# A change to a kernel

A Trainium2 kernel in raw Bass. Each change is traced through the code before it is run; then its result is given, and at the end why.

## The inputs

The reference program's inputs, by name, type and shape:

~~~text
x: float32 [16, 112, 256]
ctx_1024: float32 [16, 375, 256]
L0_attn_wq: float32 [256, 64]
L0_attn_bq: float32 [64]
L0_attn_wk: float32 [256, 64]
L0_attn_bk: float32 [64]
L0_attn_wv: float32 [256, 64]
L0_attn_bv: float32 [64]
L0_attn_wo: float32 [64, 256]
L0_attn_bo: float32 [256]
L0_xattn_Wqkv: float32 [256, 768]
L0_xattn_bqkv: float32 [768]
L0_xattn_Wqkv_aux: float32 [256, 768]
L0_xattn_bqkv_aux: float32 [768]
L0_xattn_Wo: float32 [256, 256]
L0_xattn_bo: float32 [256]
L0_xattn_g: float32 [16]
L0_ffn_W_exp: float32 [256, 1024]
L0_ffn_b_exp: float32 [1024]
L0_ffn_up_weights: float32 [10, 512, 2, 2]
L0_ffn_up_bias: float32 [1024]
L0_ffn_down_weights: float32 [10, 512, 2, 2]
L0_ffn_W_con: float32 [1024, 256]
L0_ffn_b_con: float32 [256]
L0_ffn_down_bias: float32 [256]
L1_attn_qkv_w: float32 [768, 256]
L1_attn_out_w: float32 [256, 256]
L1_xattn_W_q: float32 [256, 256]
L1_xattn_W_kv: float32 [256, 512]
L1_ffn_w_gate: float32 [704, 256]
L1_ffn_w_up: float32 [704, 256]
L1_ffn_w_down: float32 [256, 704]
~~~

## The kernel

This version passes the check below. Parts that the changes do not touch are left out, as marked.

~~~python
from contextlib import ExitStack
import concourse.bass as bass
from concourse import mybir
F32 = mybir.dt.float32
BF16 = mybir.dt.bfloat16
I32 = mybir.dt.int32
ACT = mybir.ActivationFunctionType
ALU = mybir.AluOpType
AX = mybir.AxisListType
B, T, D = 16, 112, 256
TC, KT = 375, 125
NK = TC // KT
KD = D // 128
G = 4
NG = B // G
H, HD = 16, 16
HS = 64
HID = 1024
NHT = HID // 128
FF = 704
BLK = 16
# ... lines 22 to 25 left out
CHB = -(-3 * FF * D // 128 // BLK // NCH)
EXPONENT = 0x7F800000
# ... lines 28 to 34 stand in the diff
    def __call__(self, name):
# ... lines 36 to 38 left out
def bcast(ap, dim, n):
    shape = list(ap.shape)
    shape.insert(dim, n)
    return ap.unsqueeze(dim).broadcast_to(shape)
def build(nc, a, c, out):
    with ExitStack() as ctx:
        def sb(name, shape, dt=F32):
            return ctx.enter_context(nc.sbuf_tensor(name, shape, dt))
# ... lines 47 to 49 left out
        PS = ps("PS", [128, 4, 512])
        PT = ps("PT", [128, 2, 512])
        PO = ps("PO", [128, 2, 512])
        X = sb("X", [T, B, D])
        ident = sb("ident", [128, 128])
        identb = sb("identb", [T, T], BF16)
        causal = sb("causal", [T, T])
        causalb = sb("causalb", [T, T], BF16)
        headsum = sb("headsum", [128, 128])
        rope = sb("rope", [T, 2, HD])
        a_wqk = sb("a_wqk", [128, KD, 2, HS])
# ... lines 61 to 66 stand in the diff
        x_wa = sb("x_wa", [128, KD, 2 * D])
        x_wo = sb("x_wo", [128, KD, D])
        x_bqk = sb("x_bqk", [128, 2, KD])
# ... lines 70 to 73 left out
        x_g = sb("x_g", [KT, H])
        x_gate = sb("x_gate", [KT, 2, H])
        pmask = sb("pmask", [128, 8])
        x_kb = sb("x_kb", [128, 2, KD, 2])
        x_qb = sb("x_qb", [128, KD, 2])
        f_up = sb("f_up", [128, KD, HID])
        f_turned = sb("f_turned", [128, KD, HID])
# ... lines 81 to 87 left out
        ln_less = sb("ln_less", [T, 2])
        f_down = sb("f_down", [128, NHT, D])
# ... lines 90 to 98 left out
        m_wgu = (f_up[:, :, 0:FF], f_down[:].rearrange("p t d -> p (t d)")[:, 0:KD * FF].rearrange("p (k n) -> p k n", k=KD))
# ... lines 100 to 102 left out
        stats = sb("stats", [T, G, 6])
# ... lines 104 to 109 stand in the diff
        tick_g = sb("tick_g", [1, 5])
        eps_ln = sb("eps_ln", [128, 1])
        eps_rms = sb("eps_rms", [128, 1])
        qT = sb("qT", [128, KD, 4 * T])
        kT = sb("kT", [128, KD, T + TC])
# ... lines 115 to 119 left out
        negmax = sb("negmax", [T, H, 2])
        sums = sb("sums", [T, 2, 2, H])
        rden = sb("rden", [T, 2, H])
# ... lines 123 to 126 left out
        big = sb("big", [128, 9232])
# ... lines 128 to 134 left out
        def ln_vector(v, n, src, w, nb, dst=None):
            ln_measure(v, n, src, w, nb)
            ln_apply(v, n, src, w, nb, dst)
        def ln_measure(v, n, src, w, nb=1):
# ... lines 139 to 146 left out
        def ln_apply(v, n, src, w, nb=1, dst=None):
# ... lines 148 to 151 left out
            last.then_inc(s("ln_xn"), 1)
        def ln_scalar(act, n, w, nb):
            act.wait_ge(s("ln_meanvar"), w + NORMS[n])
            act.activation(logvar[:, 0:nb], meanvar[:, 0:nb, 1], ACT.Ln,
                           bias=eps_ln[0:T, :]).then_inc(s("ln_logvar"), 1)
            act.wait_ge(s("ln_logvar"), w + NORMS[n])
            act.activation(rstd[:, 0:nb], logvar[:, 0:nb], ACT.Exp,
                           scale=-0.5).then_inc(s("ln_rstd"), 1)
# ... lines 160 to 299 stand in the diff
                sp.wait_ge(s(read), b * each + at)
                sp.dma_start(ctxn[:], ctx_tiles[b + 1]).then_inc(s("ctx"), 16)
        def rounds(engine, body):
# ... lines 303 to 310 left out
        NB2 = NK + 1
# ... lines 312 to 320 left out
        rd2 = sums[:].rearrange("p a b h -> p (a b h)")[:, 0:16].rearrange("p (e w r) -> p e w r", e=2, w=2)
        F0, F1 = PT[:, 0, :], PT[:, 1, :]
        def has(b):
            return not isinstance(b, int) or 0 <= b < B
# ... lines 325 to 333 stand in the diff
            for r in range(B - 1, B + 2):
                body(r, r % 2)
        def halves(i):
            return ((0, 1), (2, 3)) if i % 2 == 0 else ((2, 3), (0, 1))
        def p2_tensor(pe):
# ... lines 339 to 393 left out
            def maxima(b, m):
                for e in range(2):
                    last = pe.transpose(F1[:, e * T:(e + 1) * T], nm2[:, m, e, :, :].rearrange("p r x -> p (r x)"), ident[0:T, 0:T])
                last.then_inc(s("x_nt"), 1)
            def turned(b, m):
                at_least(pe, "x_oev", b * 2 + (m + 1))
                for j in range(4):
                    last = pe.transpose((F0, F1)[m][0:T, j * 128:(j + 1) * 128], oT2[:, m, j, :], ident[:])
                last.then_inc(s("x_tr"), 1)
# ... lines 403 to 409 left out
            def body(r, par):
# ... lines 411 to 490 left out
                if has(r - 2):
# ... lines 492 to 495 left out
                    for k in range(KD):
# ... lines 497 to 503 stand in the diff
                if not has(r - 1):
# ... lines 505 to 507 left out
                act.activation(prob2[:, e, g:g + 2, :, :].rearrange("p r c q -> p r (c q)"), PS[0:KT, g:g + 2, 0:NB2 * T],
                               ACT.Exp).then_inc(s("x_probs"), 1)
            def sums_out(b, m):
                act.wait_ge(s("x_pv"), b * 4 + (2 * m + 2))
                act.activation(oT2[:, m, :, :].rearrange("p j t -> p (j t)"), PO[:, 0, 0:4 * T], ACT.Copy).then_inc(s("x_oev"), 1)
            def queries_keys(b, par, m):
                act.wait_ge(s("x_qk"), b * 2 + (m + 1))
                for e in range(2):
                    last = act.activation(qe[par][:, m, e, :], PH[:, 0:T], ACT.Identity,
                                          scale=pmask[:, 2 + e:3 + e], bias=x_qb[:, m, e:e + 1])
# ... lines 518 to 527 left out
            def body(r, par):
# ... lines 529 to 541 left out
                if has(r - 3):
                    act.activation(xnall[0:T, r - 3, :], X[:, r - 3, :], ACT.Identity, scale=rstd[:, 0:1],
                                   bias=ln_less[:, 1:2]).then_inc(s("ln_xn"), 1)
# ... lines 545 to 548 left out
                if has(r + 1):
                    for f in range(2):
                        act.wait_ge(s("x_ctr"), r * 2 + (f + 3))
                        act.activation(ctxT[:, f, :], (F0, F1)[f][:, 0:TC], ACT.Copy).then_inc(s("x_ctxT"), 1)
                exponentials(r, 6)
                if has(r + 1):
                    queries_keys(r + 1, 1 - par, 0)
# ... lines 556 to 567 stand in the diff
                if not has(r):
                    return
                v.wait_ge(s("x_unit"), r * NU + (i + 1))
                for part, (lo, hi) in enumerate(((0, T), (T, T + TC))):
                    last = v.tensor_reduce(nm2[:, m, e, g:g + 2, 16 * (1 - e) + part], PS[0:T, g:g + 2, lo:hi], AX.X,
                                           ALU.max, negate=True)
                last.then_inc(s("x_max"), 1)
            def shifted(b, par, m):
                v.wait_ge(s("x_nt"), b * 2 + (m + 1))
                q = qe[par][:, m, :, :].rearrange("p e t -> p (e t)")
                v.tensor_tensor(q, F1[:, 0:2 * T], q, ALU.add).then_inc(s("x_qm"), 1)
# ... lines 579 to 589 left out
            def body(r, par):
# ... lines 591 to 626 left out
                if has(r - 2):
                    v.wait_ge(s("x_op"), r - 1)
                    v.wait_ge(s("x_xb"), r - 1)
                    v.tensor_tensor(X[:, r - 2, :], PH[0:T, 0:D], X[:, r - 2, :], ALU.add).then_inc(s("x_x"), 1)
                    v.wait_ge(s("x_x"), r - 1)
                    v.memset(tick_v[:, 1:2], 0.0)
                    if has(r - 3):
# ... lines 634 to 642 stand in the diff
            for w in range(2):
                for m in range(KD):
# ... lines 645 to 657 stand in the diff
            fold.load(0)
# ... lines 659 to 669 stand in the diff
            for i in range(B, NF):
                fold.stage(i)
        def p3_tensor(pe):
            pe.wait_ge(s("f_ready"), 1)
            def inputs(g):
                pe.wait_ge(s("f_xs"), g + 1)
                for k in range(KD):
                    for j in range(G):
                        last = pe.transpose(PT[:, k, j * T:(j + 1) * T], xn[:, j, k * 128:(k + 1) * 128],
                                            ident[0:T, 0:T])
                last.then_inc(s("f_tr"), 1)
# ... lines 681 to 734 left out
            def turned(g):
                v.wait_ge(s("f_tr"), g + 2)
                v.tensor_copy(xnT[:], PT[:, :, 0:G * T]).then_inc(s("f_xnT"), 1)
# ... lines 738 to 796 left out
            def weighted(vals):
                for m in range(KD):
                    for e in range(2):
                        j = 2 * m + e
                        for g in range(4):
                            last = pe.matmul(SUM4[32 * g:32 * g + HD + 1, j * T:(j + 1) * T], vals[0:T, NK, 8 * m + 2 * g + e, :],
                                             prob4[:, g, j, :], start=True, stop=True)
                last.then_inc(s("r_pv"), 1)
            def turned():
                for j in range(4):
                    last = pe.transpose(TURN4[0:T, j * 128:(j + 1) * 128], oT4[:, j * T:(j + 1) * T], ident[:])
                last.then_inc(s("r_tr"), 1)
# ... lines 809 to 964 left out
        BANK_A, BANK_B = PT[:, 0, :], PT[:, 1, :]
        STEPS5 = ((0, 1), (2, 3), (4, 5))
        def p5_tensor(pe):
            def scores(q, k, j):
                for at, n in enumerate(STEPS5[j]):
                    m, t = n // NK, n % NK
                    for r in range(4):
                        rows = slice(32 * r, 32 * r + 32)
                        last = pe.matmul(PS[0:KT, r, at * 2 * T:(at + 1) * 2 * T], k[rows, m, T + t * KT:T + (t + 1) * KT],
                                         q[rows, m, :, :].rearrange("p e t -> p (e t)"), start=True, stop=True)
                last.then_inc(s("c_scores"), 1)
            def weighted(v, j):
                for n in STEPS5[j]:
                    m, t = n // NK, n % NK
                    for g in range(2):
                        for c in range(4):
                            at = (2 * m + g) * T
                            h = 4 * g + c
                            last = pe.matmul(PO[32 * c:32 * c + HD + 1, 0, at:at + T], v[:, t, 8 * m + h, :],
                                             prob5[:, n, h // 2, h % 2 * T:(h % 2 + 1) * T],
                                             start=n == 0 and g == 0, stop=t == NK - 1, skip_group_check=True)
                last.then_inc(s("c_pv"), 1)
# ... lines 987 to 1000 left out
            def turned(r):
                pe.wait_ge(s("c_oT"), r - 1)
                for g in range(4):
                    last = pe.transpose(PO[0:T, 0, g * 128:(g + 1) * 128], oT5[:, g * T:(g + 1) * T], ident[:])
                last.then_inc(s("c_back"), 1)
# ... lines 1006 to 1155 left out
            def body(b, q, first=False):
                if not first:
                    gp.wait_ge(s("c_xtr"), b)
                    take_wait(gp)
                gp.tensor_copy(xn[:, 0, :], xnall[0:T, b, :]).then_inc(s("c_xs"), 1)
                for m in range(KD):
                    gp.wait_ge(s("c_q"), b * 2 + (m + 1))
                    gp.tensor_tensor(q[:, m, :, :], bcast(qT[:, m, 0:T], 1, 2), bcast(pmask[:, 2:4], 2, T),
                                     ALU.mult).then_inc(s("c_qm"), 1)
# ... lines 1165 to 1235 left out
            def body(b, ahead=True):
                gate(b + 1)
                up(b + 1, 0)
                turn(b)
                up(b + 1, 1)
                if ahead:
                    tokens(b + 2)
                down(b)
# ... lines 1244 to 1267 left out
            def body(b, ahead=True):
                gate(b + 1)
                turn(b)
                if ahead:
                    act.wait_ge(s("m_u"), b * 2 + 4)
                    tokens(b + 2)
# ... lines 1274 to 1324 left out
        raw_r = big[:, 0:8 * D].rearrange("p (m d) -> p m d", m=8)
# ... lines 1326 to 1329 left out
        swork = [big[:, 4096 + i * CHB * BLK:4096 + (i + 1) * CHB * BLK] for i in range(2)]
        class Fold:
            def __init__(self, gp):
                self.gp, self.done = gp, 0
# ... lines 1334 to 1340 stand in the diff
                self.done += 1
# ... lines 1342 to 1379 left out
            def column(self):
                gp = self.gp
                gp.wait_ge(s("ld_col"), 16 * (NHT + 4))
                for k in range(3):
                    old, new = (f_col, f_hb) if k % 2 == 0 else (f_hb, f_col)
                    pairs = [(lo, lo | 1 << k) for lo in range(NHT) if not lo >> k & 1]
                    for q, ab in enumerate(pairs):
                        for r in range(2):
                            for col in range(2):
                                co = f_high[:, k, q, 2 * r + col:2 * r + col + 1]
                                self.step((new, f_colp)[col][:, ab[r]:ab[r] + 1], old[:, ab[col]:ab[col] + 1], co, ALU.mult)
                    self.settle()
                    self.step(new[:], new[:], f_colp[:], ALU.add)
                    self.settle()
# ... lines 1394 to 1411 stand in the diff
            for t in range(NHT):
                for k in range(KD):
                    last = pe.transpose(PS[:, t // 2, (t % 2) * D + k * 128:(t % 2) * D + (k + 1) * 128],
                                        f_turned[:, k, t * 128:(t + 1) * 128], ident[:])
            last.then_inc(s("f_back"), 1)
        def back_scalar(act):
            act.wait_ge(s("f_back"), 1)
            act.activation(f_down[:].rearrange("p t d -> p (t d)"), PS[:].rearrange("p b n -> p (b n)"),
                           ACT.Copy).then_inc(s("f_ready"), 1)
        def setup_loads_1(sp):
            sp.dma_start(f_down[:], a["L0_ffn_W_con"].rearrange("(t p) n -> p t n", p=128)).then_inc(s("ld_con"), 16)
# ... lines 1423 to 1439 left out
        def loads_3(sp):
# ... lines 1441 to 1443 left out
            gate, up = a["L1_ffn_w_gate"], a["L1_ffn_w_up"]
            for dst, src in ((gu[:, 0:n // 128, :], gate[0:n].rearrange("(t p) d -> p t d", p=128)),
                             (gu[0:FF - n, n // 128, :], gate[n:FF]),
                             (gu[FF - n:128, n // 128, :], up[0:n + 128 - FF]),
# ... lines 1448 to 1460 stand in the diff
            pe.wait_ge(s("c_x"), B)
            for k in range(KD):
# ... lines 1463 to 1468 left out
                if k == 0:
                    for t in range(NTD):
                        n = min(128, FF - t * 128)
                        for m in range(2):
                            dst = (PT[0:n, t // 2, :] if t < 4 else PO[0:n, 0, :])[:, (t % 2) * D + m * 128:(t % 2) * D + (m + 1) * 128]
# ... lines 1474 to 1483 left out
        def p6_weights_vector(v):
            v.wait_ge(s("m_wtr"), 2)
            v.tensor_copy(m_wd[:, 0:4, :], PT[:].rearrange("p b (t n) -> p (b t) n", n=D))
# ... lines 1487 to 1494 stand in the diff
            last.then_inc(s("r_wcopy"), 1)
            v.wait_ge(s("r_wcopy"), 1)
            v.wait_ge(s("ld_r"), 64)
            v.tensor_copy(c_wk[:], raw_kv[:].rearrange("p k (n e) -> p k n e", e=2)[:, :, :, 0])
            v.tensor_copy(c_wv[:], raw_kv[:].rearrange("p k (n e) -> p k n e", e=2)[:, :, :, 1]).then_inc(s("w_done"), 1)
            v.memset(m_flat[:, 3 * FF * D // 128:], 0.0).then_inc(s("w_done"), 1)
        PH = PO[:, 1, :]
        Xg = X[:].rearrange("p (g j) d -> p g j d", j=G)
# ... lines 1503 to 1510 stand in the diff
        NCONST, NW = 5, 10
        block = ctx.enter_context(nc.Block())
        @block.sync
        def _(sp):
# ... lines 1515 to 1528 stand in the diff
                for i in range(2):
                    sp.dma_start(x_bqk[:, i, :], a["L0_xattn_bqkv"][i * D:(i + 1) * D].rearrange("(m p) -> p m", p=128)).then_inc(s("ld_w"), 16)
                sp.dma_start(x_bka[:], a["L0_xattn_bqkv_aux"][D:2 * D].rearrange("(m p) -> p m", p=128)).then_inc(s("ld_w"), 16)
                sp.dma_start(x_bv[:], a["L0_xattn_bqkv"][2 * D:3 * D].partition_broadcast(T)).then_inc(s("ld_w"), 16)
                sp.dma_start(x_bva[:], a["L0_xattn_bqkv_aux"][2 * D:3 * D].partition_broadcast(KT)).then_inc(s("ld_w"), 16)
                sp.dma_start(x_bo[:], a["L0_xattn_bo"].partition_broadcast(T)).then_inc(s("ld_w"), 16)
                sp.dma_start(x_g[:], a["L0_xattn_g"].partition_broadcast(KT)).then_inc(s("ld_w"), 16)
# ... lines 1536 to 1542 left out
            for lo, hi in OUT:
                sp.wait_ge(s("m_x"), hi + 1)
                sp.dma_start(out[lo:hi].rearrange("b t d -> t b d"), X[:, lo:hi, :]).then_inc(s("stored"), 16)
            sp.wait_ge(s("stored"), 16 * len(OUT))
        @block.gpsimd
        def _(gp):
            gp.memset(tick_g[:], 0.0).then_inc(s("tick"), 1)
            gp.wait_ge(s("tick"), 1)
# ... lines 1551 to 1557 stand in the diff
            gp.wait_ge(s("ld_f"), 16 * 2)
            gp.tensor_tensor(f_bo[:], f_bo[:], f_bd[:], ALU.add).then_inc(s("f_bias"), 1)
# ... lines 1560 to 1563 left out
            p5_gpsimd(gp)
# ... lines 1565 to 1578 stand in the diff
            p5_scalar(act)
# ... lines 1580 to 1583 left out
        def _(v):
            v.memset(eps_ln[:], LN_EPS).then_inc(s("consts"), 1)
            v.memset(tick_a[:], 0.0)
# ... lines 1587 to 1604 stand in the diff
            p4_vector(v)
# ... lines 1606 to 1608 left out
            p6_weights_vector(v)
# ... lines 1610 to 1621 stand in the diff
            p4_tensor(pe)
# ... lines 1623 to 1639 left out
    sign = np.where(np.arange(HD) % 2 == 0, -1, 1).astype(np.float32)
    c["rope"] = np.stack([np.cos(wide), np.sin(wide) * sign], 1).astype(np.float32)
    return c
def kernel(**inputs):
# ... lines 1644 to 1648 left out
    arrays, args, consts = {}, {}, {}
    for name, value in inputs.items():
        v = _np.ascontiguousarray(value)
        arrays[f"in_{name}"] = v
        args[name] = nc.dram_tensor(f"in_{name}", v.shape, _mybir.dt.from_np(v.dtype), kind="ExternalInput").ap()
    for name, v in constants().items():
        arrays[f"const_{name}"] = v
        consts[name] = nc.dram_tensor(f"const_{name}", v.shape, _mybir.dt.from_np(v.dtype), kind="ExternalInput").ap()
# ... lines 1657 to 1660 left out
~~~

## The check

Each version is built for the chip and then run in the instruction-level simulator with its race detector on. The run must end, and the outputs must be finite and agree with the reference within bounds. A version can fail by a data race, a semaphore race, a deadlock, NaN or inf, wrong values, a read of memory that it has not written, or a refusal by the build. The simulator fills memory that was never written with NaN and refuses most reads of bytes that still belong to an earlier tile.

## Change 1, to the kernel above

~~~diff
--- before.py
+++ after.py
@@ -28,7 +28,7 @@
 ROUND = 0.75 * 2.0 ** 23
 BELOW = 1.0 - 2.0 ** -22
 OUT = ((0, 6), (6, 11), (11, 14), (14, 16))
-NORMS = {"a": 0, "x": NG, "f": 2 * NG, "r": 2 * NG + B, "c": 3 * NG + B, "m": 3 * NG + 2 * B}
+NORMS = {"f": NG, "r": NG + B, "c": 2 * NG + B, "m": 2 * NG + 2 * B}
 class Sems:
     def __init__(self, nc, ctx):
         self.nc, self.ctx, self.made = nc, ctx, {}
@@ -61,6 +61,7 @@
         a_wv = sb("a_wv", [128, KD, HS])
         a_wo = sb("a_wo", [HS, D])
         a_bqk = sb("a_bqk", [HS, 2])
+        a_bqs = sb("a_bqs", [HS, 1])
         a_bv = sb("a_bv", [T, HS])
         a_bo = sb("a_bo", [T, D])
         x_w = sb("x_w", [128, KD, 3 * D])
@@ -104,6 +105,11 @@
         meanvar = sb("meanvar", [T, G, 2])
         logvar = sb("logvar", [T, G])
         rstd = sb("rstd", [T, G])
+        n_stats = sb("n_stats", [T, G, 6])
+        n_meanvar = sb("n_meanvar", [T, G, 2])
+        n_logvar = sb("n_logvar", [T, G])
+        n_rstd = sb("n_rstd", [T, G])
+        y_less = sb("y_less", [T, G])
         xn = sb("xn", [T, G, D])
         xnT = sb("xnT", [128, KD, G * T])
         tick_v = sb("tick_v", [1, 3])
@@ -160,140 +166,237 @@
         def ln_shift(act, n, w):
             act.wait_ge(s("ln_rstd"), w + NORMS[n])
             act.activation(ln_less[:, 0:1], rstd[:, 0:1], ACT.Copy, scale=-1.0).then_inc(s("ln_less"), 1)
-            act.wait_ge(s("ln_less"), w * 2 - 1)
+            act.wait_ge(s("ln_less"), w * 2 + (NG - 1))
             act.activation(ln_less[:, 1:2], meanvar[:, 0, 0:1], ACT.Copy, scale=ln_less[:, 0:1]).then_inc(s("ln_less"), 1)
-            act.wait_ge(s("ln_less"), w * 2)
+            act.wait_ge(s("ln_less"), w * 2 + NG)
             act.activation(tick_a[:, 0:1], tick_a[:, 1:2], ACT.Copy)
-        def ln_tensor(pe, count, nb, src=xn):
-            pe.wait_ge(s("ln_xn"), count)
-            for k in range(KD):
-                for j in range(nb):
-                    last = pe.transpose(PS[:, k, j * T:(j + 1) * T], src[:, j, k * 128:(k + 1) * 128],
-                                        ident[0:T, 0:T])
-            last.then_inc(s("ln_tr"), 1)
-        def ln_copy(act, n, w, nb):
-            act.wait_ge(s("ln_tr"), w)
-            act.activation(xnT[:, :, 0:nb * T], PS[:, 0:KD, 0:nb * T], ACT.Copy).then_inc(s("ln_xnT"), 1)
         def take_wait(gp, at=0):
             gp.tensor_tensor(tick_g[:, at:at + 1], tick_g[:, 3:4], tick_g[:, 4:5], ALU.add)
-        def norm_a(g):
-            return g + 1 if isinstance(g, int) and g < 2 else g * 2 - 1
-        def groups(engine, body, between=None):
-            for g in range(NG):
-                body(g, norm_a(g + 1) if g + 1 < NG else None, norm_a(g + 1) + 1 if 0 < g < NG - 1 else 2 * NG - 1 if g else None)
-                if between and g == NG - 2:
-                    between(engine)
+        def ours(g):
+            return 0 <= g < NG
         def p1_vector(v):
-            def norm_next(g, w):
-                ln_vector(v, "a", lambda j: Xg[:, g, j, :], w, G)
-            def norm_last(g, w):
-                v.wait_ge(s("a_x"), g + 1)
-                v.memset(tick_v[:, 1:2], 0.0)
-                ln_vector(v, "a", lambda j: Xg[:, g, j, :], w, G, dst=lambda j: xnallg[:, g, j, :])
-            def body(g, w_next, w_last):
-                w = g + 1
-                v.wait_ge(s("a_qkv"), w)
-                v.tensor_scalar(kT[0:HS, 0, 0:G * T], PS[0:HS, 3, 0:G * T], a_bqk[:, 1:2], None,
-                                ALU.add).then_inc(s("a_k"), 1)
-                v.tensor_tensor(p1v, PO[0:T, 0, 0:G * HS].rearrange("p (j h) -> p j h", j=G),
-                                bcast(a_bv[:], 1, G), ALU.add).then_inc(s("a_v"), 1)
-                v.wait_ge(s("a_scores"), w)
-                v.scalar_tensor_tensor(out=p1s, in0=PT[0:T, 0, 0:G * T].rearrange("p (j k) -> p j k", j=G),
-                                       scalar=HS ** -0.5, in1=bcast(causal[:], 1, G),
-                                       op0=ALU.mult, op1=ALU.add).then_inc(s("a_masked"), 1)
-                v.wait_ge(s("a_masked"), w)
-                v.tensor_reduce(negmax[:, 0:G, 0], p1s, AX.X, ALU.max, negate=True).then_inc(s("a_max"), 1)
-                v.wait_ge(s("a_probs"), w)
-                v.reciprocal(rden[:, 0, 0:G], sums[:, 0, 0, 0:G]).then_inc(s("a_rden"), 1)
-                if w_next is not None:
-                    if isinstance(g, int):
-                        v.wait_ge(s("ld_x"), 16)
-                    norm_next(g + 1, w_next)
-                if w_last is not None:
-                    norm_last(g - 1, w_last)
-                v.wait_ge(s("a_rden"), w)
-                v.wait_ge(s("a_out"), w)
-                v.wait_ge(s("a_xb"), w)
+            def norm_in(g):
                 for j in range(G):
-                    last = v.scalar_tensor_tensor(out=Xg[:, g, j, :], in0=PS[0:T, j // 2, (j % 2) * D:(j % 2 + 1) * D],
+                    last = v.bn_stats(n_stats[:, j, :], Xg[:, g, j, :])
+                last.then_inc(s("n_measured"), 1)
+                v.wait_ge(s("n_measured"), 2 * g + 1)
+                v.memset(tick_v[:, 0:1], 0.0)
+                for j in range(G):
+                    last = v.bn_aggr(n_meanvar[:, j, :], n_stats[:, j, :])
+                last.then_inc(s("n_measured"), 1)
+                v.wait_ge(s("n_scale"), 2 * g + 2)
+                for j in range(G):
+                    last = v.tensor_scalar(xnallg[:, g, j, :], Xg[:, g, j, :], n_meanvar[:, j, 0:1], n_rstd[:, j:j + 1],
+                                           ALU.subtract, ALU.mult)
+                last.then_inc(s("n_xn"), 1)
+            def residual(g):
+                v.wait_ge(s("a_rden"), g + 1)
+                v.wait_ge(s("a_xb"), g + 1)
+                v.wait_ge(s("a_out"), g + 1)
+                for j in range(G):
+                    last = v.scalar_tensor_tensor(out=Xg[:, g, j, :], in0=PO[0:T, j // 2, (j % 2) * D:(j % 2 + 1) * D],
                                                   scalar=rden[:, 0, j:j + 1], in1=Xg[:, g, j, :],
                                                   op0=ALU.mult, op1=ALU.add)
                 last.then_inc(s("a_x"), 1)
-            norm_next(0, 1)
-            groups(v, body)
-            norm_last(NG - 1, 2 * NG)
+            def norm_out(g):
+                v.wait_ge(s("a_x"), g + 1)
+                v.memset(tick_v[:, 1:2], 0.0)
+                for j in range(G):
+                    last = v.bn_stats(stats[:, j, :], Xg[:, g, j, :])
+                last.then_inc(s("ln_stats"), 1)
+                v.wait_ge(s("ln_stats"), g + 1)
+                v.memset(tick_v[:, 0:1], 0.0)
+                for j in range(G):
+                    last = v.bn_aggr(meanvar[:, j, :], stats[:, j, :])
+                last.then_inc(s("ln_meanvar"), 1)
+            def shift_out(g):
+                v.wait_ge(s("ln_rstd"), g + 1)
+                if g > 0:
+                    v.wait_ge(s("ln_xn"), g)
+                v.scalar_tensor_tensor(out=y_less[:], in0=meanvar[:, :, 0], scalar=-1.0, in1=rstd[:],
+                                       op0=ALU.mult, op1=ALU.mult).then_inc(s("ln_less"), 1)
+            def heads(g):
+                v.wait_ge(s("a_qkv"), g + 1)
+                v.tensor_scalar(kT[0:HS, 0, 0:G * T], PS[0:HS, 3, 0:G * T], a_bqk[:, 1:2], None,
+                                ALU.add).then_inc(s("a_k"), 1)
+                v.tensor_tensor(p1v[g % 2], PO[0:T, 0, 0:G * HS].rearrange("p (j h) -> p j h", j=G),
+                                bcast(a_bv[:], 1, G), ALU.add).then_inc(s("a_v"), 1)
+            def denominators(g):
+                v.wait_ge(s("a_probs"), g + 1)
+                v.reciprocal(rden[:, 0, 0:G], sums[:, 0, 0, 0:G]).then_inc(s("a_rden"), 1)
+            def maxima(g):
+                v.wait_ge(s("a_scores"), g + 1)
+                v.tensor_reduce(negmax[:, 0:G, 0], PT[0:T, 0, 0:G * T].rearrange("p (j k) -> p j k", j=G), AX.X,
+                                ALU.max, negate=True).then_inc(s("a_max"), 1)
+            norm_in(0)
+            v.wait_ge(s("ld_c"), 16 * NCONST)
+            v.tensor_copy(identb[:], ident[0:T, 0:T]).then_inc(s("consts"), 1)
+            v.tensor_scalar(causalb[:], causal[:], 1e19, None, ALU.mult).then_inc(s("consts"), 1)
+            v.wait_ge(s("ld_x1"), 16)
+            norm_in(1)
+            v.wait_ge(s("ld_a"), 16 * 4)
+            for g in range(NG + 1):
+                if g < 2:
+                    norm_in(g + 2)
+                if ours(g - 2):
+                    residual(g - 2)
+                    norm_out(g - 2)
+                if ours(g):
+                    heads(g)
+                if ours(g - 1):
+                    denominators(g - 1)
+                if ours(g):
+                    maxima(g)
+                if ours(g - 2):
+                    shift_out(g - 2)
+            weights_vector(v)
+            p2_tables(v)
+            residual(NG - 1)
+            v.memset(PS[96:128, :, NK * T:NB2 * T], 0.0)
+            v.wait_ge(s("a_x"), NG)
+            v.memset(PO[:, 0, :], 0.0).then_inc(s("x_tables"), 1)
+            return norm_out, shift_out
         def p1_gpsimd(gp):
             fold = Fold(gp)
             for g in range(NG):
-                gp.wait_ge(s("ln_xn"), norm_a(g))
+                gp.wait_ge(s("n_xn"), g + 1)
                 gp.tensor_tensor(Xg[:, g, :, :], Xg[:, g, :, :], bcast(a_bo[:], 1, G), ALU.add).then_inc(s("a_xb"), 1)
-                if g == 0:
+                if g == 1:
                     fold.row()
             return fold
         def p1_scalar(act):
-            def body(g, w_next, w_last):
-                w = g + 1
-                ln_copy(act, "a", w, G)
-                act.wait_ge(s("a_qkv"), w)
-                act.activation(qT[0:HS, 0, 0:G * T], PS[0:HS, 2, 0:G * T], ACT.Identity,
-                               bias=a_bqk[:, 0:1]).then_inc(s("a_q"), 1)
-                act.wait_ge(s("a_max"), w)
+            def norm_in(g):
+                act.wait_ge(s("n_measured"), 2 * g + 2)
+                act.activation(n_logvar[:], n_meanvar[:, :, 1], ACT.Ln, bias=eps_ln[0:T, :]).then_inc(s("n_scale"), 1)
+                act.wait_ge(s("n_scale"), 2 * g + 1)
+                act.activation(n_rstd[:], n_logvar[:], ACT.Exp, scale=-0.5).then_inc(s("n_scale"), 1)
+            def norm_out(g):
+                act.wait_ge(s("ln_meanvar"), g + 1)
+                act.activation(logvar[:], meanvar[:, :, 1], ACT.Ln, bias=eps_ln[0:T, :]).then_inc(s("ln_logvar"), 1)
+                act.wait_ge(s("ln_logvar"), g + 1)
+                act.activation(rstd[:], logvar[:], ACT.Exp, scale=-0.5).then_inc(s("ln_rstd"), 1)
+            def apply_out(g):
+                act.wait_ge(s("ln_less"), g + 1)
                 for j in range(G):
-                    last = act.activation(p1p[:, j, :], p1s[:, j, :], ACT.Exp, bias=negmax[:, j, 0:1],
-                                          accum_out=sums[:, 0, 0, j:j + 1])
-                last.then_inc(s("a_probs"), 1)
-                act.wait_ge(s("a_ptr"), w)
-                act.activation(p1pT, PT[0:T, 1, 0:G * T], ACT.Copy).then_inc(s("a_pT"), 1)
-                if w_next is not None:
-                    ln_scalar(act, "a", w_next, G)
-                act.wait_ge(s("a_z"), w)
-                act.activation(p1z, PO[0:HS, 1, 0:G * T], ACT.Copy).then_inc(s("a_zT"), 1)
-                if w_last is not None:
-                    ln_scalar(act, "a", w_last, G)
-            ln_scalar(act, "a", 1, G)
-            groups(act, body, turn_scalar)
-            ln_scalar(act, "a", 2 * NG, G)
+                    last = act.activation(xnallg[:, g, j, :], Xg[:, g, j, :], ACT.Identity, scale=rstd[:, j:j + 1],
+                                          bias=y_less[:, j:j + 1])
+                last.then_inc(s("ln_xn"), 1)
+            def turned_in(g):
+                act.wait_ge(s("n_tr"), g + 1)
+                act.activation(xnT[:], PS[:, 0:KD, 0:G * T], ACT.Copy).then_inc(s("n_xnT"), 1)
+            norm_in(0)
+            act.wait_ge(s("ld_qkv"), 16 * 5)
+            act.activation(a_bqs[:], a_bqk[:, 0:1], ACT.Copy, scale=HS ** -0.5).then_inc(s("gate"), 1)
+            turned_in(0)
+            norm_in(1)
+            act.wait_ge(s("gate"), 1)
+            for g in range(NG + 1):
+                if g < 2:
+                    norm_in(g + 2)
+                if ours(g - 2) and ours(g):
+                    turn_scalar(act, g - 2)
+                if ours(g):
+                    act.wait_ge(s("a_qkv"), g + 1)
+                    act.activation(qT[0:HS, 0, 0:G * T], PS[0:HS, 2, 0:G * T], ACT.Identity, scale=HS ** -0.5,
+                                   bias=a_bqs[:]).then_inc(s("a_q"), 1)
+                if ours(g - 1):
+                    act.wait_ge(s("a_ptr"), g)
+                    act.activation(p1pT, PT[0:T, 1, 0:G * T], ACT.Copy).then_inc(s("a_pT"), 1)
+                if ours(g - 2):
+                    norm_out(g - 2)
+                if ours(g - 1):
+                    act.wait_ge(s("a_z"), g)
+                    act.activation(p1z, PO[0:HS, 1, 0:G * T], ACT.Copy).then_inc(s("a_zT"), 1)
+                if ours(g + 1):
+                    turned_in(g + 1)
+                if ours(g):
+                    act.wait_ge(s("a_max"), g + 1)
+                    for j in range(G):
+                        last = act.activation(p1p[:, j, :], PT[0:T, 0, j * T:(j + 1) * T], ACT.Exp, bias=negmax[:, j, 0:1],
+                                              accum_out=sums[:, 0, 0, j:j + 1])
+                    last.then_inc(s("a_probs"), 1)
+                if ours(g - 2):
+                    apply_out(g - 2)
+            return norm_out, apply_out
         def p1_tensor(pe):
-            def body(g):
-                w = g + 1
-                if g > 0:
-                    pe.wait_ge(s("a_x"), g)
-                ln_tensor(pe, norm_a(g), G)
-                pe.wait_ge(s("ln_xnT"), w)
+            def inputs(g):
+                pe.wait_ge(s("n_xn"), g + 1)
+                for k in range(KD):
+                    for j in range(G):
+                        last = pe.transpose(PS[:, k, j * T:(j + 1) * T], xnallg[:, g, j, k * 128:(k + 1) * 128], ident[0:T, 0:T])
+                last.then_inc(s("n_tr"), 1)
+            def projections(g):
+                pe.wait_ge(s("n_xnT"), g + 1)
                 for i in range(2):
                     for k in range(KD):
                         pe.matmul(PS[0:HS, 2 + i, 0:G * T], a_wqk[:, k, i, :], xnT[:, k, :],
                                   start=k == 0, stop=k == KD - 1)
+                if ours(g - 1):
+                    pe.wait_ge(s("a_v"), g)
+                if ours(g - 2):
+                    pe.wait_ge(s("a_x"), g - 1)
                 for j in range(G):
                     for k in range(KD):
                         last = pe.matmul(PO[0:T, 0, j * HS:(j + 1) * HS], xnT[:, k, j * T:(j + 1) * T],
                                          a_wv[:, k, :], start=k == 0, stop=k == KD - 1)
                 last.then_inc(s("a_qkv"), 1)
-                pe.wait_ge(s("a_q"), w)
-                pe.wait_ge(s("a_k"), w)
-                for j in range(G):
-                    last = pe.matmul(PT[0:T, 0, j * T:(j + 1) * T], qT[0:HS, 0, j * T:(j + 1) * T],
-                                     kT[0:HS, 0, j * T:(j + 1) * T], start=True, stop=True)
-                last.then_inc(s("a_scores"), 1)
-                pe.wait_ge(s("a_probs"), w)
+            def turned(g):
+                pe.wait_ge(s("a_probs"), g + 1)
                 for j in range(G):
                     last = pe.transpose(PT[0:T, 1, j * T:(j + 1) * T], p1p[:, j, :], ident[0:T, 0:T])
                 last.then_inc(s("a_ptr"), 1)
-                pe.wait_ge(s("a_pT"), w)
-                pe.wait_ge(s("a_v"), w)
+            def scores(g):
+                pe.wait_ge(s("a_q"), g + 1)
+                pe.wait_ge(s("a_k"), g + 1)
+                pe.matmul(PT[0:T, 0, 0:G * T].rearrange("p (j n) -> p j n", j=G), identb[:], bcast(causalb[:], 1, G),
+                          start=True, stop=False, skip_group_check=True)
                 for j in range(G):
-                    last = pe.matmul(PO[0:HS, 1, j * T:(j + 1) * T], p1v[:, j, :],
+                    last = pe.matmul(PT[0:T, 0, j * T:(j + 1) * T], qT[0:HS, 0, j * T:(j + 1) * T],
+                                     kT[0:HS, 0, j * T:(j + 1) * T], start=False, stop=j == G - 1, skip_group_check=True)
+                last.then_inc(s("a_scores"), 1)
+            def weighted(g):
+                pe.wait_ge(s("a_pT"), g + 1)
+                pe.wait_ge(s("a_v"), g + 1)
+                if g > 0:
+                    pe.wait_ge(s("a_x"), g)
+                for j in range(G):
+                    last = pe.matmul(PO[0:HS, 1, j * T:(j + 1) * T], p1v[g % 2][:, j, :],
                                      p1pT[:, j * T:(j + 1) * T], start=True, stop=True)
                 last.then_inc(s("a_z"), 1)
-                pe.wait_ge(s("a_zT"), w)
+            def output(g):
+                pe.wait_ge(s("a_zT"), g + 1)
+                pe.wait_ge(s("a_v"), min(g + 2, NG))
                 for j in range(G):
-                    last = pe.matmul(PS[0:T, j // 2, (j % 2) * D:(j % 2 + 1) * D],
+                    last = pe.matmul(PO[0:T, j // 2, (j % 2) * D:(j % 2 + 1) * D],
                                      p1z[:, j * T:(j + 1) * T], a_wo[:], start=True, stop=True)
                 last.then_inc(s("a_out"), 1)
-            for g in range(NG):
-                body(g)
-                if g == NG - 2:
-                    turn_tensor(pe)
+            inputs(0)
+            pe.wait_ge(s("ld_qkv"), 16 * 5)
+            pe.wait_ge(s("consts"), 5)
+            for g in range(NG + 1):
+                if ours(g):
+                    if g >= 2:
+                        pe.wait_ge(s("n_xnT"), g + 1)
+                        turn_tensor(pe, g - 2)
+                    projections(g)
+                if ours(g - 1):
+                    turned(g - 1)
+                if ours(g):
+                    scores(g)
+                else:
+                    weights_tensor(pe, 0)
+                if ours(g - 1):
+                    weighted(g - 1)
+                if ours(g + 1):
+                    if g >= 2:
+                        pe.wait_ge(s("f_turned"), 2 * (g - 1))
+                    inputs(g + 1)
+                elif not ours(g):
+                    weights_tensor(pe, 1)
+                if ours(g - 1):
+                    if g == 1:
+                        pe.wait_ge(s("ld_a"), 16 * 4)
+                    output(g - 1)
         ctx_tiles = a["ctx_1024"].rearrange("b (k p) d -> b p k d", p=KT)
         def ctx_load(sp, read, each, at):
             with sp.Fori(0, B - 1, 1) as b:
@@ -325,9 +428,11 @@
         def at_least(engine, name, n):
             if not isinstance(n, int) or n > 0:
                 engine.wait_ge(s(name), n)
-        def rounds2(engine, body):
+        def rounds2(engine, body, after_first=None):
             for r in range(-1, 3):
                 body(r, r % 2)
+                if r < 0 and after_first:
+                    after_first()
             with engine.Fori(0, (B - 4) // 2, 1) as c:
                 body(c * 2 + 3, 1)
                 body(c * 2 + 4, 0)
@@ -497,7 +602,7 @@
                         last = pe.matmul(PH[0:T, 0:D], oT[:, k, :], x_wo[:, k, :], start=k == 0, stop=k == KD - 1)
                     last.then_inc(s("x_op"), 1)
             rounds2(pe, body)
-        def p2_scalar(act):
+        def p2_scalar(act, norm_out, apply_out):
             def exponentials(r, i):
                 m, e = i // 4, i // 2 % 2
                 g = halves(i)[0][0]
@@ -556,12 +661,15 @@
                 exponentials(r, 7)
                 if has(r + 1):
                     context_keys(r + 1, 1 - par, 0)
-            rounds2(act, body)
+            def last_norm():
+                norm_out(NG - 1)
+                apply_out(NG - 1)
+            rounds2(act, body, last_norm)
             ln_scalar(act, "f", B, 1)
             ln_shift(act, "f", B)
             act.activation(xnall[0:T, B - 1, :], X[:, B - 1, :], ACT.Identity, scale=rstd[:, 0:1],
                            bias=ln_less[:, 1:2]).then_inc(s("ln_xn"), 1)
-        def p2_vector(v):
+        def p2_vector(v, norm_out, shift_out):
             def maxima(r, i):
                 m, e = i // 4, i // 2 % 2
                 g = halves(i)[1][0]
@@ -634,9 +742,17 @@
                         v.wait_ge(s("ln_xn"), r - 2 + NORMS["f"])
                         v.memset(tick_v[:, 2:3], 0.0)
                     ln_measure(v, "f", lambda j: X[:, r - 2, :], r - 1)
-            v.memset(PS[96:128, :, NK * T:NB2 * T], 0.0)
+            def last_norm():
+                norm_out(NG - 1)
+                shift_out(NG - 1)
+            v.wait_ge(s("x_tables"), 1)
+            rounds2(v, body, last_norm)
+        def p2_tables(v):
+            v.wait_ge(s("gate"), 3)
+            v.tensor_scalar(x_gate[:], x_gate[:], 1.0, 1e30, ALU.add, ALU.min).then_inc(s("gate"), 1)
+            v.wait_ge(s("w_done"), 2)
+            v.wait_ge(s("gate"), 4)
             v.memset(nm2, 0.0)
-            v.memset(PO[:, 0, :], 0.0)
             for vals in vals2:
                 v.tensor_copy(vals[:, 0:NK, :, HD], bcast(x_gate[:, 1, :], 1, NK))
                 v.tensor_copy(vals[0:T, NK, :, HD], x_gate[0:T, 0, :])
@@ -645,13 +761,9 @@
                     v.scalar_tensor_tensor(out=x_kb[:, w, m, :], in0=pmask[:, 0:2], scalar=x_bqk[:, 1, m:m + 1] if w == 0 else x_bka[:, m:m + 1],
                                            in1=pmask[:, 4 + 2 * w:6 + 2 * w], op0=ALU.mult, op1=ALU.add)
             for m in range(KD):
-                last = v.tensor_scalar(x_qb[:, m, :], pmask[:, 2:4], x_bqk[:, 0, m:m + 1], None, ALU.mult)
-            last.then_inc(s("x_tables"), 1)
-            v.wait_ge(s("x_tables"), 1)
-            rounds2(v, body)
+                v.tensor_scalar(x_qb[:, m, :], pmask[:, 2:4], x_bqk[:, 0, m:m + 1], None, ALU.mult)
         def p2_gpsimd(gp, fold):
-            gp.wait_ge(s("ln_xn"), 1 + NORMS["x"])
-            gp.wait_ge(s("a_x"), NG)
+            gp.wait_ge(s("ln_xn"), 1)
             for b in range(2):
                 gp.tensor_copy(xn[:, b, :], xnall[0:T, b, :]).then_inc(s("x_xs"), 1)
                 gp.tensor_tensor(X[:, b, :], X[:, b, :], x_bo[:], ALU.add).then_inc(s("x_xb"), 1)
@@ -659,11 +771,12 @@
             fold.load(1)
             fold.column()
             gp.wait_ge(s("x_tables"), 1)
-            gp.wait_ge(s("ln_xn"), NG + NORMS["x"])
             for i in range(2):
                 fold.stage(i)
             for b in range(2, B):
                 gp.wait_ge(s("x_xtr"), b - 1)
+                if b % G == 0:
+                    gp.wait_ge(s("ln_xn"), b // G + 1)
                 gp.tensor_copy(xn[:, b % 2, :], xnall[0:T, b, :]).then_inc(s("x_xs"), 1)
                 gp.tensor_tensor(X[:, b, :], X[:, b, :], x_bo[:], ALU.add).then_inc(s("x_xb"), 1)
                 fold.stage(b)
@@ -1334,7 +1447,7 @@
             def load(self, i):
                 src = a["L0_ffn_up_weights"][i] if i < NST else a["L0_ffn_down_weights"][NF - 1 - i]
                 if i == 0:
-                    self.gp.wait_ge(s("f_turned"), 2)
+                    self.gp.wait_ge(s("f_turned"), 4)
                 self.gp.dma_start(f_coefs[i % 2], src.partition_broadcast(128).rearrange("p n r c -> p n (r c)")).then_inc(
                     s("f_coef%d" % (i % 2)), 16)
             def step(self, out, in0, in1, op):
@@ -1394,18 +1507,14 @@
                 self.step(f_hb[:], f_hb[:], f_upb[:], ALU.add)
                 self.settle()
                 gp.sem_inc(s("f_hb"), 1)
-        def turn_tensor(pe):
+        def turn_tensor(pe, k):
             pe.wait_ge(s("ld_con"), 16)
-            for k in range(KD):
-                for t in range(NHT):
-                    bank = PS[:, 2 + t // 4, :] if k == 0 else PT[:, t // 4, :]
-                    last = pe.transpose(bank[:, (t % 4) * 128:(t % 4 + 1) * 128], f_down[:, t, k * 128:(k + 1) * 128], ident[:])
-                last.then_inc(s("f_turn"), 1)
-        def turn_scalar(act):
-            act.wait_ge(s("f_turn"), 1)
-            act.activation(f_turned[:, 0, :], PS[:, 2:4, :].rearrange("p b n -> p (b n)"), ACT.Copy).then_inc(s("f_turned"), 1)
-            act.wait_ge(s("f_turn"), 2)
-            act.activation(f_turned[:, 1, :], PT[:].rearrange("p b n -> p (b n)"), ACT.Copy).then_inc(s("f_turned"), 1)
+            for t in range(NHT):
+                last = pe.transpose(PS[:, t // 4, (t % 4) * 128:(t % 4 + 1) * 128], f_down[:, t, k * 128:(k + 1) * 128], ident[:])
+            last.then_inc(s("f_turned"), 1)
+        def turn_scalar(act, k):
+            act.wait_ge(s("f_turned"), 2 * k + 1)
+            act.activation(f_turned[:, k, :], PS[:, 0:2, :].rearrange("p b n -> p (b n)"), ACT.Copy).then_inc(s("f_turned"), 1)
         def back_tensor(pe):
             pe.wait_ge(s("folded"), 1)
             pe.wait_ge(s("x_probs"), B * NU)
@@ -1448,13 +1557,12 @@
                              (gu[:, n // 128 + 1:, :], up[n + 128 - FF:FF].rearrange("(t p) d -> p t d", p=128)),
                              (raw_d, a["L1_ffn_w_down"].rearrange("(m p) k -> p m k", p=128))):
                 sp.dma_start(dst, src).then_inc(s("ld_d"), 16)
-        def weights_tensor(pe):
+        def weights_tensor(pe, k):
             pe.wait_ge(s("ld_r"), 64)
-            pe.wait_ge(s("a_x"), NG)
-            for k in range(KD):
-                for m in range(8):
-                    last = pe.transpose(PS[:, 2 * k + m // 4, (m % 4) * 128:(m % 4 + 1) * 128],
-                                        raw_r[:, m, k * 128:(k + 1) * 128], ident[:])
+            pe.wait_ge(s("f_turned"), 4)
+            for m in range(8):
+                last = pe.transpose(PS[:, 2 * k + m // 4, (m % 4) * 128:(m % 4 + 1) * 128],
+                                    raw_r[:, m, k * 128:(k + 1) * 128], ident[:])
             last.then_inc(s("r_wtr"), 1)
         def p6_weights_tensor(pe):
             pe.wait_ge(s("m_wq"), NCH * NQX)
@@ -1487,8 +1595,8 @@
             v.tensor_copy(m_wd[:, 4, :], PO[:, 0, 0:D])
             v.tensor_copy(m_wd[0:64, 5, :], PO[0:64, 0, D:2 * D]).then_inc(s("m_wdcopy"), 1)
         def weights_vector(v):
-            v.wait_ge(s("r_wtr"), 1)
             for k in range(KD):
+                v.wait_ge(s("r_wtr"), k + 1)
                 v.tensor_copy(r_w[:, k, 0:512], PS[:, 2 * k, :])
                 v.tensor_copy(r_w[:, k, 512:768], PS[:, 2 * k + 1, 0:256])
                 last = v.tensor_copy(r_wo[:, k, :], PS[:, 2 * k + 1, 256:512])
@@ -1503,8 +1611,7 @@
         xnallg = xnall[0:T].rearrange("p (g j) d -> p g j d", j=G)
         hT = big[:, 0:NHT * G * T].rearrange("p (t q) -> p t q", t=NHT)
         sq = sb("sq", [128, KD, T + TC])
-        p1v = big[0:T, 2048:2048 + G * HS].rearrange("p (j h) -> p j h", j=G)
-        p1s = big[0:T, 2304:2304 + G * T].rearrange("p (j k) -> p j k", j=G)
+        p1v = [big[0:T, i:i + G * HS].rearrange("p (j h) -> p j h", j=G) for i in (2048, 2048 + G * HS)]
         p1p = big[0:T, 2752:2752 + G * T].rearrange("p (j k) -> p j k", j=G)
         p1pT = big[0:T, 3200:3200 + G * T]
         p1z = big[0:HS, 3648:3648 + G * T]
@@ -1515,14 +1622,15 @@
             with nc.allow_non_contiguous_dma(reason="small biases, feature on partition"):
                 sp.dma_start(X[:, 0:G, :], a["x"][0:G].rearrange("b t d -> t b d")).then_inc(s("ld_x0"), 16)
                 for i, n in enumerate(("wq", "wk")):
-                    sp.dma_start(a_wqk[:, :, i, :], a["L0_attn_" + n].rearrange("(k p) h -> p k h", p=128)).then_inc(s("ld_a"), 16)
-                sp.dma_start(a_wv[:], a["L0_attn_wv"].rearrange("(k p) h -> p k h", p=128)).then_inc(s("ld_a"), 16)
+                    sp.dma_start(a_wqk[:, :, i, :], a["L0_attn_" + n].rearrange("(k p) h -> p k h", p=128)).then_inc(s("ld_qkv"), 16)
+                sp.dma_start(a_wv[:], a["L0_attn_wv"].rearrange("(k p) h -> p k h", p=128)).then_inc(s("ld_qkv"), 16)
+                for i, n in enumerate(("bq", "bk")):
+                    sp.dma_start(a_bqk[:, i:i + 1], a["L0_attn_" + n].unsqueeze(1)).then_inc(s("ld_qkv"), 16)
+                sp.dma_start(X[:, G:2 * G, :], a["x"][G:2 * G].rearrange("b t d -> t b d")).then_inc(s("ld_x1"), 16)
+                sp.dma_start(a_bv[:], a["L0_attn_bv"].partition_broadcast(T)).then_inc(s("ld_a"), 16)
                 sp.dma_start(a_wo[:], a["L0_attn_wo"]).then_inc(s("ld_a"), 16)
-                sp.dma_start(a_bqk[:, 0:1], a["L0_attn_bq"].unsqueeze(1)).then_inc(s("ld_a"), 16)
-                sp.dma_start(a_bqk[:, 1:2], a["L0_attn_bk"].unsqueeze(1)).then_inc(s("ld_a"), 16)
-                sp.dma_start(a_bv[:], a["L0_attn_bv"].partition_broadcast(T)).then_inc(s("ld_a"), 16)
                 sp.dma_start(a_bo[:], a["L0_attn_bo"].partition_broadcast(T)).then_inc(s("ld_a"), 16)
-                sp.dma_start(X[:, G:B, :], a["x"][G:B].rearrange("b t d -> t b d")).then_inc(s("ld_x"), 16)
+                sp.dma_start(X[:, 2 * G:B, :], a["x"][2 * G:B].rearrange("b t d -> t b d")).then_inc(s("ld_a"), 16)
                 setup_loads_1(sp)
                 for t, src in ((x_w, a["L0_xattn_Wqkv"]), (x_wa, a["L0_xattn_Wqkv_aux"][:, D:3 * D]), (x_wo, a["L0_xattn_Wo"])):
                     sp.dma_start(t[:], src.rearrange("(k p) n -> p k n", p=128)).then_inc(s("ld_w"), 16)
@@ -1551,7 +1659,7 @@
             for t, n in ((pmask, "pmask"), (ident, "ident"), (causal, "causal"), (headsum, "headsum")):
                 gp.dma_start(t[:], c[n]).then_inc(s("ld_c"), 16)
             gp.dma_start(rope[:], c["rope"]).then_inc(s("ld_c"), 16)
-            gp.wait_ge(s("ld_a"), 16 * 8)
+            gp.wait_ge(s("ld_a"), 16 * 4)
             gp.wait_ge(s("ld_c"), 16 * NCONST)
             fold = p1_gpsimd(gp)
             gp.wait_ge(s("ld_w"), 16 * NW)
@@ -1565,14 +1673,13 @@
             p6_gpsimd(gp)
         @block.scalar
         def _(act):
-            act.wait_ge(s("ld_a"), 16 * 8)
             act.wait_ge(s("consts"), 3)
             act.preload_act_table_set("natural_log_exp_and_others")
-            p1_scalar(act)
+            norm_out, apply_out = p1_scalar(act)
             act.wait_ge(s("ld_w"), 16 * NW)
             for i, sign in enumerate((1.0, -1.0)):
-                act.activation(x_gate[:, i, :], x_g[:], ACT.Exp, scale=sign).then_inc(s("gate_exp"), 1)
-            p2_scalar(act)
+                act.activation(x_gate[:, i, :], x_g[:], ACT.Exp, scale=sign).then_inc(s("gate"), 1)
+            p2_scalar(act, norm_out, apply_out)
             back_scalar(act)
             p3_scalar(act)
             p4_scalar(act)
@@ -1587,18 +1694,8 @@
             v.memset(eps_rms[:], RMS_EPS).then_inc(s("consts"), 1)
             v.memset(PT[:], 0.0).then_inc(s("consts"), 1)
             v.wait_ge(s("ld_x0"), 16)
-            v.wait_ge(s("ld_a"), 16 * 8)
-            v.wait_ge(s("ld_c"), 16 * NCONST)
-            v.tensor_copy(identb[:], ident[0:T, 0:T]).then_inc(s("consts"), 1)
-            v.tensor_scalar(causalb[:], causal[:], 1e19, None, ALU.mult).then_inc(s("consts"), 1)
-            p1_vector(v)
-            v.wait_ge(s("a_x"), NG)
-            weights_vector(v)
-            v.wait_ge(s("gate_exp"), 2)
-            v.tensor_scalar(x_gate[:], x_gate[:], 1.0, 1e30, ALU.add, ALU.min).then_inc(s("gate"), 1)
-            v.wait_ge(s("w_done"), 2)
-            v.wait_ge(s("gate"), 1)
-            p2_vector(v)
+            norm_out, shift_out = p1_vector(v)
+            p2_vector(v, norm_out, shift_out)
             v.wait_ge(s("x_x"), B)
             p3_vector(v)
             v.wait_ge(s("f_x"), B)
@@ -1610,12 +1707,11 @@
             p6_vector(v)
         @block.tensor
         def _(pe):
-            pe.wait_ge(s("ld_a"), 16 * 8)
             pe.wait_ge(s("ld_c"), 16 * NCONST)
-            pe.wait_ge(s("consts"), 5)
+            pe.wait_ge(s("consts"), 3)
             p1_tensor(pe)
-            weights_tensor(pe)
             pe.wait_ge(s("ld_w"), 16 * NW)
+            pe.wait_ge(s("a_x"), NG)
             p2_tensor(pe)
             back_tensor(pe)
             p3_tensor(pe)
~~~

### Trace

1. Diff in order.
 - NORMS: "a" and "x" go; "f" starts at NG.
 - New SBUF tensors: a_bqs, n_stats, n_meanvar, n_logvar, n_rstd, y_less.
 - ln_shift: offsets become NG-1 and NG.
 - Phase 1 is rewritten and skewed. New semaphores are n_measured, n_scale, n_xn, n_tr, n_xnT. Output projection moves from PS to PO banks 0/1. The mask is a bf16 matmul into PT bank 0, and p1v is doubled.
 - Last group's norm goes after round -1 of phase 2. p2_tables runs before residual(3).
 - gpsimd waits ln_xn per group.
 - turn_tensor/turn_scalar share f_turned and PS banks 0/1; Fold.load waits 4.
 - weights_tensor is split by k.
 - Loads regroup into ld_qkv, ld_x1, ld_a. gate replaces gate_exp.

2. NORMS. ln_stats, ln_meanvar, ln_logvar, ln_rstd and ln_xn each get one increment per output group, 4 in all, so "f" = 4 and its 16 batches end at 20 = "r". Phase r adds 4 (24 = "c"), c adds 16 (40 = "m"). These agree.

3. ln_less. shift_out gives 1..4 on vector. ln_shift w=1 raises it to 5 and waits `w * 2 + (NG - 1)` = 5, then 6. Could vector's 4th come late and mix with scalar's? apply_out(3) waits ln_less 4 on scalar first. Closed.

4. Load counts. ld_qkv: wq, wk, wv, bq, bk = 5. ld_a: bv, wo, bo, X[8:16] = 4. ld_x1 covers X[4:8]. norm_in(1) follows ld_x1; norm_in(2) follows ld_a on vector. PE takes ld_qkv before projections and ld_a at g=1 before output(0). Scalar writes a_bqs after ld_qkv and waits gate 1 before using it. kT's bias a_bqk is reached on vector through a_qkv. identb and causalb are consts 4 and 5, awaited by PE before scores.

5. norm_in buffers. Scalar raises n_scale to 2g+1 and 2g+2; vector waits 2g+2 and writes xnallg. n_meanvar(g+1) is written after the Ln that n_scale covers. n_rstd(g+1) is written after n_measured 2g+4, whose increment follows vector's reads in its FIFO. gpsimd adds a_bo only after n_xn g+1.

6. First trips. Scalar's norm_in(0) needs only vector, turned_in(0) needs n_tr 1 from inputs(0), which needs n_xn 1. Vector's norm_in(1) then gets n_scale 4. g=0: projections(0) fills PS 2, 3 and PO 0; scores(0) waits a_q 1, a_k 1; maxima(0) gives a_max 1; inputs(1) rewrites PS 0/1 after n_xnT 1. No cycle.

7. g=1 on PE. projections(1) waits a_v 1 before rewriting PO 0. turned(0) waits a_probs 1, so scores(1) may rewrite PT 0 after both readers. weighted(0) writes PO 1; output(0) waits a_zT 1 and a_v 2, so neither PO bank has a pending reader. Closed.

8. g=2. Vector: residual(0) (a_out 1), norm_out(0), heads(2). PE: n_xnT 3, turn_tensor(0) into PS 0/1, projections(2) with a_x 1, scores(2), weighted(1) with a_x 1, f_turned 2, inputs(3). Scalar copies the turn before q(2). p1v[0] is rewritten after a_out 1, hence after weighted(0). sums(g) is rewritten after a_max g+1, issued behind reciprocal(g-1). negmax(g) follows denominators' wait on a_probs g. p1p follows a_ptr, p1pT follows a_z, xnT follows a_qkv.

9. f_turned has two incrementers. PE makes 1, scalar waits 1 and makes 2, PE waits 2 before inputs(3), then makes 3 at g=3, scalar makes 4. No value has two possible sources. gate likewise is 1, 2, 3 from scalar and 4 from vector after its wait on 3.

10. g=3 and g=4. output(2) waits a_v min(4, 4) = 4, given by heads(3). At g=4, turned(3), weights_tensor(0) with f_turned 4, weighted(3) with a_x 3, weights_tensor(1), output(3). Vector at g=4 runs residual(2), norm_out(2), denominators(3), shift_out(2), weights_vector (r_wtr 1, 2), then p2_tables waits gate 3. Scalar reaches gate 3 after apply_out(2), which needs ln_less 3, already given. No cycle in the printed waits. The issue point of the ld_r loads is left out.

11. Mask matmul. It covers PT 0, columns 0:448, partitions 0:112, with start=True; four start=False matmuls add their 112 columns. The Trainium skill says a first_mm matmul clears the bank's bits and sets those of its output, so the sums accumulate. identb as stationary yields causalb[q, k]. Scaling by HS ** -0.5 is applied to q and its bias once.

12. Output norm. y_less = -mean * rstd. meanvar(g+1) is rewritten after vector waited ln_rstd g+1; y_less waits ln_xn g. apply_out overwrites xnallg group g long after n_tr g+1. gpsimd touches X[4], X[8], X[12] after ln_xn 2, 3, 4. shift_out(3) and norm_out(3) follow round -1 on both engines, so they pair.

13. p2_tables before residual(3). Does nm2 or vals2 overlay something of phase 1 still live? After r_wtr 2, weighted(3) has finished, so p1v, p1p and p1pT are dead, but output(3) may still read p1z, big 3648:4096. The addresses of nm2 and vals2 are left out. No printed line shows an overlap; this stays open.

14. PSUM at the join. The PS memset follows residual(3) and vector's own PS copies; the PO 0 memset follows a_x 4. PE enters phase 2 after a_x 4, so PH has no pending reader. PE's own wait on x_tables, if any, is left out.

15. gpsimd lost its a_x NG wait. X[:, 0:2] belongs to group 0, finished at ln_xn 1; xn has no phase 1 user now. Fold.load waits f_turned 4; where f_coefs lies is left out.

16. Weighing: every printed reuse and count closes. The riskiest new access is the table writes of p2_tables beside output(3)'s read of p1z; the printed r_wtr wait covers every other phase 1 view in big. A race there is possible but not shown. The forecast is a pass, with a data race as the main alternative.

Verdict before the run: it passes the check (chance of passing: 66 in 100).

### Result

The version passed the check. It also gave the right result on a Trainium2 chip.

## Why change 1 passed

A near version failed with a data race:

~~~text
RaceCondition: Single-core race (core 0)
WRITE(PO) without proper synchronization with prior op READ(PO) which is DVE instruction #141, but this WRITE is only synchronized with DVE instructions through #129.
Prior Instruction I-1888 : DVE TensorScalarPtr wait:S[a_out]>=4 out=[dt.float32@X_set+3072:[[4096, 112], [1, 256]]] in=[dt.float32@PO_set:[[1024, 112], [1, 256]], dt.float32@rden_set:[[32, 112], [1, 1]], dt.float32@X_set+3072:[[4096, 112], [1, 256]]] op0=AluOpType.mult reverse0=False op1=AluOpType.add reverse1=False apply_transpose=False is_tensor_scalar_addr=False is_scalar_tensor_tensor=True is_tensor_tensor_scan=False negate_second_output=False 
[cut]
~~~

From that version to this one:

~~~diff
--- before.py
+++ after.py
@@ -254,4 +254,5 @@
             residual(NG - 1)
             v.memset(PS[96:128, :, NK * T:NB2 * T], 0.0)
+            v.wait_ge(s("a_x"), NG)
             v.memset(PO[:, 0, :], 0.0).then_inc(s("x_tables"), 1)
             return norm_out, shift_out
~~~

The tightest place is the vector engine's own join at the end of phase 1. The output projection now lands in PO banks 0 and 1, so `residual(NG - 1)` reads `in0=PO[0:T, j // 2, ...]`. Soon afterwards `v.memset(PO[:, 0, :], 0.0)` overwrites bank 0. Between them stands `v.wait_ge(s("a_x"), NG)`. The residual's last instruction raises `a_x` to 4, so the memset starts after the bank 0 reads of j = 0 and 1.

The near version lacks only that wait. Its message names the read: `wait:S[a_out]>=4`, input PO, output `X_set+3072`. That is batch 12 (12 × 256 = 3072), hence group 3, j = 0. The message as printed does not name the write, but the diff does: the one added line stands directly before this memset, and PE already waits `a_x` NG before phase 2 in both versions.

The deciding rule comes from the message: the race detector does not take issue order on the vector engine as ordering a write after a read. The Trainium skill's VectorE page measures a same-engine read after write as unsafe without a semaphore, but gives no such measurement for a write after a read. No chip run of the near version is shown, so harm there is unsettled. Before the change the projection went to PS, and vector waited `a_x` NG before `weights_vector`, well ahead of the PO memset.

The trace in hindsight. Step 14 met the deciding place: "the PO 0 memset follows a_x 4". It did not say whose reads that wait protects, the PO reads of `residual(3)`, and step 16 ranked the writes of `p2_tables` beside the read of p1z as riskiest instead. The near version's message points to the PO pair.

The recount agrees: norms 4, 20, 24, 40; `ln_less` 5 and 6; `f_turned` 1 to 4.

Step 13 rested on the left-out addresses of nm2 and vals2, step 10 on the issue point of the ld_r loads, step 14 on a possible x_tables wait in PE, and step 15 on the place of f_coefs. The pass shows that the simulator found no race or hang there; the single correct chip run is consistent with that.

To carry over. When an output moves to another PSUM bank, check what the reading engine itself later writes over the bytes it read in that bank, and find the wait or explicit drain between its last read and that write, even when both stand on one queue.
